# A change to a kernel

A Trainium2 kernel in raw Bass. Each change is traced through the code before it is run; then its result is given, and at the end why.

## The inputs

From the reference program:

~~~python
kernel_name = 'mk_decoder_preln_d1_seqx_r8_2d640b'
~~~

The reference program's inputs, by name, type and shape:

~~~text
x: float32 [8, 128, 512]
ctx_4096: float32 [8, 128, 512]
L0_attn_w_q: float32 [512, 4096]
L0_attn_w_k: float32 [512, 1024]
L0_attn_w_v: float32 [512, 1024]
L0_attn_w_o: float32 [4096, 512]
L0_ffn_gate_qweight: int32 [64, 1376]
L0_ffn_gate_scales: float16 [4, 1376]
L0_ffn_gate_zeros: int32 [4, 172]
L0_ffn_up_qweight: int32 [64, 1376]
L0_ffn_up_scales: float16 [4, 1376]
L0_ffn_up_zeros: int32 [4, 172]
L0_ffn_down_qweight: int32 [172, 512]
L0_ffn_down_scales: float16 [11, 512]
L0_ffn_down_zeros: int32 [11, 64]
~~~

## The kernel

This version passes the check below. Parts that the changes do not touch are left out, as marked.

~~~python
from contextlib import ExitStack
import numpy as np
import concourse.bass as bass
from concourse import mybir
ALU = mybir.AluOpType
ACT = mybir.ActivationFunctionType
AX_X = mybir.AxisListType.X
F32 = mybir.dt.float32
F32R = mybir.dt.float32r
F16 = mybir.dt.float16
I32 = mybir.dt.int32
I8 = mybir.dt.int8
P = 128
EPS = 1e-5
MASKED = -1e30
NIBBLES = 8
PRIME = 2
def decoder_kernel(nc, x, ctx_in, ctx_turned, w_q, w_k, w_v, w_o,
                   gate_q, gate_s, gate_z, up_q, up_s, up_z, down_q, down_s, down_z, out):
    NB, S, H = x.shape
    T = NB * S
    HC = H // P
    NG = w_k.shape[1] // P
    HG = w_q.shape[1] // w_k.shape[1]
    HALF = 512
    NH = T // HALF
    BH = HALF // S
    INTER = gate_q.shape[1]
    NT = (INTER + P - 1) // P
    SCALE = float(P) ** -0.5
    assert S == P and H == HALF and NH == 2 and HG == 4 and NG % 2 == 0
    HBLK = ["k", "v"] + [f"q{j}" for j in range(HG)]
    BLOCKS = [(u, 1) for u in HBLK] + [(u, 0) for u in HBLK]
    NBLK = len(BLOCKS)
    FILL = {0: [0, 1], 1: [2, 3], 2: [4], 3: [5], 4: [6], 5: [7], 6: [8], 7: [9], 8: [10], 9: [11]}
    TURN_V = {1: 1, 6: 0}
    SLOTS = NB + 2
    AT_NORM2, AT_SIM, AT_NORM3 = 3, 4, 6
    ALL_SLOTS = NB + AT_NORM3
    EARLY = 4
    STRIPS = 2 * HC + (NT + 1) // 2
    STEPS = 4
    STRIP_LOADS = 16 * 4
    assert STRIPS == 2 * (NG - 1) and 2 * H <= INTER and INTER % (2 * NIBBLES) == 0
    RING_GU, RING_D, RING_I, LAG = 4, 3, 3, 2
    SPLIT = {0: ["o0", "o1"], 1: ["o2", "o3"], 2: ["k"], 3: ["v"], 4: ["q0"], 5: ["q1"], 6: ["q2"], 7: ["q3"]}
    FIRST_UNITS = len(HBLK)
    UNITS = len(HBLK) + HG
    DEVIATIONS = [(0, 2), (2, 2), (4, 2), (6, 2)]
    WARM_FIRST, WARM_NEXT = 14, 3
    with ExitStack() as stack:
        def sem(name):
            return stack.enter_context(nc.semaphore(name))
        def allocator(scope):
            return lambda name, shape, dt=F32: scope.enter_context(nc.sbuf_tensor(name, shape, dt))
        sb = allocator(stack)
        xacc = sb("xacc", [P, NB, H])
# ... lines 58 to 67 left out
        gu_s = sb("gu_s", [P, 2, NT, HC])
        d_s = sb("d_s", [P, HC, NT])
        ident16 = sb("ident16", [P, P], F16)
        gw = sb("gw", [P, RING_GU, 2, HC, P], F32R)
# ... lines 72 to 88 left out
        sb = allocator(stack)
        cx = sb("cx", [P, NB, H])
        sb("behind_cx", [P, 3 * INTER + 2 * INTER // NIBBLES - NB * H], I32)
        psum = stack.enter_context(nc.psum_tensor("psum", [P, 8, HALF], F32))
        BK_S, BK_T, BK_PV, BK_O, BK_VT, BK_PROJ = 0, 2, 4, 6, 1, (3, 5)
        BK_XT, BK_XS, BK_XC, BK_FT = BK_VT, 7, 3, 5
        unpacked_w = nc.dram_tensor("unpacked_w", [STRIPS, P, INTER], F32)
# ... lines 96 to 123 left out
            ft_hi = sb("ft_hi", [P, HC, T], F32R)
            ft_lo = sb("ft_lo", [P, HC, T], F32R)
            f_g = sb("f_g", [P, 2, T])
            f_u = sb("f_u", [P, 2, T])
# ... lines 128 to 134 left out
            int_hi = sb("int_hi", [P, RING_I, T], F32R)
            int_lo = sb("int_lo", [P, RING_I, T], F32R)
            o_sum = sb("o_sum", [P, HC, T])
            o_part = sb("o_part", [P, 2, T])
            o16 = sb("o16", [P, HC, T], F16)
            y_part = sb("y_part", [P, 3, H])
        ld_x = [sem(f"ld_x{b}") for b in range(NB)]
        ld_w = {k: sem(f"ld_w{k}") for k in "qkvo"}
        ld_cx = sem("ld_cx")
        ld_cxt = sem("ld_cxt")
# ... lines 145 to 183 left out
        ld_gu = [sem(f"ld_gu{i}") for i in range(RING_GU)]
        ld_d = [sem(f"ld_d{i}") for i in range(RING_D)]
# ... lines 186 to 189 left out
        part_done = sem("part_done")
        act_out = sem("act_out")
        dve_out = sem("dve_out")
        silu_ready = sem("silu_ready")
        int_ready = sem("int_ready")
        inthi_ready = sem("inthi_ready")
        intlo_ready = sem("intlo_ready")
        o_summed = sem("o_summed")
        last_done = sem("last_done")
        last_part = sem("last_part")
        last_dve = sem("last_dve")
        last_pool = sem("last_pool")
        y_turned = sem("y_turned")
        y_copied = sem("y_copied")
        y_dve = sem("y_dve")
        y_pool = sem("y_pool")
        stored = sem("stored")
        FIRST_BLOCKS = len(HBLK)
        CTX_BLOCKS = NG * NBLK
        LAST = NG - 1
        ATT = NG * NB
        TILE_LOADS = 16 * 2
        GU = 2 * HC
        GU_AT = (0, 1, 2, 3, 5, 6, 8, 9)
        D_AT = (4, 10, 7, 11)
        ACT_AT = (0, 1, 4, 7)
        LAST_WINDOW = NT + LAG - 2
        def gu_at(n, k):
            return GU_AT[k] if n >= LAG else k if n else GU + k
        def d_at(c, j):
            return D_AT[j] if c + LAG < NT else j
        def length(n):
            return GU * (n < NT) + GU * (n == 0) + HC * (n >= LAG)
        def part_count(n, k):
            return sum(length(i) for i in range(n)) + k + 1
        def by_act(n, k):
            return k in (ACT_AT if LAG <= n < NT else (0, 1, GU, GU + 1) if n == 0 else (0, 1) if n < LAG else (0, 2))
        def copied(n, k):
            mine = by_act(n, k)
            count = sum(by_act(i, j) == mine for i in range(n + 1) for j in range(length(i) if i < n else k + 1))
            return act_out if mine else dve_out, count
        def part_ahead(n, k):
            return (n, k - HC) if k >= HC else (n - 1, k - HC + length(n - 1))
        FIRST_AT = {SLOTS + i: 2 * i for i in range(HC)}
        def part(w, k):
            return psum[0:w, 2 * (k % HC):2 * (k % HC) + NH, :].rearrange("p a b -> p (a b)")
        LAST_TURNS = [(0, 0), (0, 1), (0, 3), (0, 2), (1, 2), (1, 3)]
        LAST_POOL = (0, 1)
        Y_POOL = (1, 3, 6)
        def weight(unit, raw=False):
            kind, j = unit[0], int(unit[1:] or 0)
            if raw:
                return {"k": lambda: wk_raw[:], "v": lambda: wv_raw[:],
                        "q": lambda: wq_raw[:, :, j * P:(j + 1) * P], "o": lambda: wo_raw[:, j]}[kind]()
            return {"k": lambda: (wk_hi[:], wk_lo[:]), "v": lambda: (wv_hi[:], wv_lo[:]),
                    "q": lambda: (wq_hi[:, j], wq_lo[:, j]), "o": lambda: (wo_hi[:, j], wo_lo[:, j])}[kind]()
        def width(n):
            return min(P, INTER - n * P)
        block = stack.enter_context(nc.Block())
        @block.sync
        def _(sp):
# ... lines 251 to 254 left out
            def load_w(kind, g):
                dst, src = {
                    "q": (wq_raw, lambda: wq_v[:, :, g * HG * P:(g + 1) * HG * P]),
                    "k": (wk_raw, lambda: wk_v[:, :, g * P:(g + 1) * P]),
                    "v": (wv_raw, lambda: wv_v[:, :, g * P:(g + 1) * P]),
                    "o": (wo_raw, lambda: wo_v[:, g * HG:(g + 1) * HG, :]),
                }[kind]
                sp.dma_start(dst[:], src()).then_inc(ld_w[kind], 16)
            def load_strip(i):
                r = i % 2
# ... lines 265 to 285 left out
            def store_strip(i):
                n = INTER if i < 2 * HC else 2 * H
                sp.dma_start(unpacked_w[i, :, 0:n], u_q[:, i % 2, 0:n].bitcast(F32)).then_inc(st_u[i % 2], 16)
            def load_gate_up(n):
                c0, w = n * P, width(n)
                for m in range(2):
                    sp.dma_start(gw[:, n % RING_GU, m, :, 0:w].bitcast(F32),
                                 unpacked_w[m * HC:(m + 1) * HC, :, c0:c0 + w].rearrange("c p n -> p c n")
                                 ).then_inc(ld_gu[n % RING_GU], 16)
            def load_down(c):
                w = width(c)
                sp.dma_start(dw[0:w, c % RING_D, :].bitcast(F32),
                             unpacked_w[2 * HC + c // 2, 0:w, (c % 2) * H:(c % 2 + 1) * H]).then_inc(ld_d[c % RING_D], 16)
# ... lines 299 to 356 left out
        def _(pe):
            for s in (score_done, pt_done, pv_done, o_done):
                pe.sem_inc(s, PRIME)
            def passes(dst, a_hi, a_lo, b_hi, b_lo, start, stop):
                pe.matmul(dst, a_hi, b_hi, start=start, stop=False)
                pe.matmul(dst, a_hi, b_lo, start=False, stop=False)
                return pe.matmul(dst, a_lo, b_hi, start=False, stop=stop)
            def turn_tile(bank, src):
                for c in range(HC):
                    mm = pe.transpose(psum[:, bank, c * P:(c + 1) * P], src[:, c * P:(c + 1) * P], ident[:])
                return mm
            def project(unit, n, bank):
                hi, lo = weight(unit)
                cols = slice(n * HALF, (n + 1) * HALF)
                for c in range(HC):
                    mm = passes(psum[:, bank, :], hi[:, c, :], lo[:, c, :], xt_hi[:, c, cols],
                                xt_lo[:, c, cols], c == 0, c == HC - 1)
                mm.then_inc(proj_done, 1)
            def turn_v():
                for k in range(BH):
                    mm = pe.transpose(psum[:, BK_VT, k * P:(k + 1) * P], vt[:, k * P:(k + 1) * P], ident[:])
                mm.then_inc(vt_done, 1)
            def warm(n):
                for _ in range(n):
                    pe.matmul(psum[:, BK_S, 0:P], ident[:], ident[:], start=True, stop=True)
            def turn_first(b):
                pe.wait_ge(ln_ready[0], b + 1)
                if b >= 2:
                    pe.wait_ge(ln_lo[0], b - 1)
                turn_tile((BK_T, BK_VT)[b % 2], xn[:, b % 2, :]).then_inc(ln_turned[0], 1)
# ... lines 387 to 401 left out
            def out_heads(g, u):
                step = g * NB
                pe.wait_ge(atlo_ready, step + u + 1 + PRIME)
                pe.wait_ge(w_lo, g * UNITS + FIRST_UNITS + HG)
                pe.wait_ge(o_added, step + u + PRIME)
                for j in range(HG):
                    mm = passes(psum[:, BK_O, :], at_hi[:, u % 2, j, :], at_lo[:, u % 2, j, :],
                                wo_hi[:, j, :], wo_lo[:, j, :], j == 0, j == HG - 1)
                mm.then_inc(o_done, 1)
            def cross_scores(t):
                b = t - AT_SIM
                if 0 <= b < NB:
                    pe.wait_ge(ln_hi[1], b + 1)
                    pe.wait_ge(ld_cxt, 16 * 2)
                    if b >= 1:
                        pe.wait_ge(xs_exp, b)
                    for c in range(HC):
                        mm = pe.matmul(psum[:, BK_XS, 0:P], query_t[:, b % 2, c, :],
                                       cxt[:, c, b * P:(b + 1) * P], start=(c == 0), stop=(c == HC - 1))
                    mm.then_inc(xs_done, 1)
            def turn_queries(t):
                b = t - AT_NORM2
                if 0 <= b < NB:
                    pe.wait_ge(ln_ready[1], b + 1)
                    if b >= 1:
                        pe.wait_ge(ln_hi[1], b)
                    else:
                        pe.wait_ge(vt_lo, NG * NH)
                    turn_tile(BK_XT, xn[:, b % 2, :]).then_inc(ln_turned[1], 1)
            def cross_output(t):
                b = t - AT_SIM
                if 0 <= b < NB:
                    pe.wait_ge(xs_prob, b + 1)
                    pe.wait_ge(ld_cx, 16)
                    if b == 0:
                        pe.wait_ge(proj_out, CTX_BLOCKS)
                    else:
                        pe.wait_ge(x_added, b)
                    pe.matmul(psum[:, BK_XC, :], xprobs[:, b % 2, :], cx[:, b, :],
                              start=True, stop=True).then_inc(xc_done, 1)
            def turn_third(t):
                b = t - AT_NORM3
                if 0 <= b < NB:
                    pe.wait_ge(ln_ready[2], b + 1)
                    if b >= 1:
                        pe.wait_ge(ln_lo[2], b)
                    else:
                        pe.wait_ge(proj_out, CTX_BLOCKS)
                    turn_tile(BK_FT, xm[:, b % 2, :]).then_inc(ln_turned[2], 1)
# ... lines 451 to 503 left out
            def part_free(n, k):
                if (n, k) >= (0, HC):
                    done, count = copied(*part_ahead(n, k))
                    pe.wait_ge(done, count)
            def gate_up_half(n, c, m, k, h):
                w, r = width(n), n % RING_GU
                cols = slice(h * HALF, (h + 1) * HALF)
                dst = psum[0:w, 2 * (k % HC) + h, :]
                pe.matmul(dst, gw[:, r, m, c, 0:w], ft_hi[:, c, cols], start=True, stop=False)
                return pe.matmul(dst, gw[:, r, m, c, 0:w], ft_lo[:, c, cols], start=False, stop=True)
            def gate_up(n, c, m):
                k = gu_at(n, 2 * c + m)
                if c == 0 and m == 0:
                    pe.wait_ge(ld_gu[n % RING_GU], (n // RING_GU + 1) * TILE_LOADS)
                part_free(n, k)
                for h in range(NH):
                    mm = gate_up_half(n, c, m, k, h)
                mm.then_inc(part_done, 1)
            def first_half(k, h):
                if k >= HC:
                    done, count = copied(0, h * GU + k - HC)
                    pe.wait_ge(done, count)
                gate_up_half(0, k // 2, k % 2, k, h).then_inc(part_done, 1)
            def down_half(c, j, h, bank):
                w, r, i = width(c), c % RING_D, c % RING_I
                cols = slice(h * HALF, (h + 1) * HALF)
                weights = dw[0:w, r, j * P:(j + 1) * P]
                pe.matmul(psum[:, bank, :], weights, int_hi[0:w, i, cols], start=True, stop=False)
                return pe.matmul(psum[:, bank, :], weights, int_lo[0:w, i, cols], start=False, stop=True)
            def down(c, j):
                k = d_at(c, j)
                if j == 0:
                    pe.wait_ge(ld_d[c % RING_D], (c // RING_D + 1) * 16)
                    pe.wait_ge(intlo_ready, c + 1)
                part_free(c + LAG, k)
                for h in range(NH):
                    mm = down_half(c, j, h, 2 * (k % HC) + h)
                mm.then_inc(part_done, 1)
            for t in range(SLOTS, ALL_SLOTS):
                cross_scores(t)
                if t == SLOTS:
                    pe.wait_ge(ln_lo[2], BH)
                    pe.wait_ge(o_added, ATT + PRIME)
                    pe.wait_ge(ld_gu[0], TILE_LOADS)
                for m in range(2):
                    first_half(FIRST_AT[t] + m, 0)
# ... lines 550 to 556 left out
                for c in range(HC):
                    gate_up(n, c, 0)
                    gate_up(n, c, 1)
            for n in range(LAG, NT):
                gate_up(n, 0, 0)
                gate_up(n, 0, 1)
                gate_up(n, 1, 0)
# ... lines 564 to 569 left out
                gate_up(n, 3, 1)
                down(n - LAG, 1)
                down(n - LAG, 3)
            for j in range(HC):
                down(NT - LAG, j)
            pe.wait_ge(ld_d[(NT - 1) % RING_D], ((NT - 1) // RING_D + 1) * 16)
            pe.wait_ge(intlo_ready, NT)
            for h in range(NH):
                for j in range(HC):
                    bank = h * HC + j
                    done, count = copied(LAST_WINDOW, bank // 2)
                    pe.wait_ge(done, count)
                    down_half(NT - 1, j, h, bank).then_inc(last_done, 1)
            pe.wait_ge(scales_ready, 3)
            for b in range(NB):
                if b < BH:
                    pe.wait_ge(last_dve, HC)
                else:
                    pe.wait_ge(last_dve, len(LAST_TURNS))
                    pe.wait_ge(last_pool, len(LAST_POOL))
                for j in range(HC):
                    mm = pe.transpose(psum[:, b, :].bitcast(F16)[:, j * P:(j + 1) * P],
                                      o16[:, j, b * P:(b + 1) * P], ident16[:])
                mm.then_inc(y_turned, 1)
        @block.scalar
        def _(act):
            def split_first(unit):
                act.copy(weight(unit)[0], weight(unit, raw=True)).then_inc(w_hi, 1)
            def tile_first(b, k, hi, bank):
                act.wait_ge(ln_turned[k], b + 1)
                act.copy(hi[:, :, b * P:(b + 1) * P],
                         psum[:, bank, :].rearrange("p (c t) -> p c t", c=HC)).then_inc(ln_hi[k], 1)
            def project_out(unit, n, bank):
                cols = slice(n * HALF, (n + 1) * HALF)
                dst = vt[:] if unit == "v" else kt[:, cols] if unit == "k" else qt[:, int(unit[1:]), cols]
                if unit[0] == "q":
                    act.mul(dst, psum[:, bank, :], SCALE).then_inc(proj_out, 1)
                else:
                    act.copy(dst, psum[:, bank, :]).then_inc(proj_out, 1)
            def v_first(n):
                act.copy(v_hi[:, n * BH:(n + 1) * BH, :],
                         psum[:, BK_VT, :].rearrange("p (a b) -> p a b", a=BH)).then_inc(vt_hi, 1)
            def first_unit(i):
                act.wait_ge(ld_w[HBLK[i][0]], 16)
                split_first(HBLK[i])
            def normalise(b, k, dst):
                act.wait_ge(rstd_ready[k], b + 1)
                if b >= 2:
                    act.wait_ge(ln_turned[k], b - 1)
                act.activation(dst[:, b % 2, :], xacc[:, b, :], ACT.Identity, bias=shift[:, b:b + 1],
                               scale=rstd[:, b:b + 1]).then_inc(ln_ready[k], 1)
            def first_out(i):
                act.wait_ge(proj_done, i + 1)
                project_out(HBLK[i], 0, BK_PROJ[i % 2])
            def first_tile(b):
                tile_first(b, 0, xt_hi, (BK_T, BK_VT)[b % 2])
# ... lines 626 to 648 left out
            def third_norm(t):
                b = t - AT_NORM3
                if 0 <= b < NB:
                    normalise(b, 2, xm)
            def queries_out(t):
                b = t - AT_NORM2
                if 0 <= b < NB:
                    act.wait_ge(ln_turned[1], b + 1)
                    if b >= 2:
                        act.wait_ge(xs_done, b - 1)
                    act.mul(query_t[:, b % 2], psum[:, BK_XT, :].rearrange("p (c t) -> p c t", c=HC),
                            SCALE).then_inc(ln_hi[1], 1)
            def third(t):
                b = t - AT_NORM3
                if 0 <= b < NB:
                    tile_first(b, 2, ft_hi, BK_FT)
# ... lines 665 to 724 left out
            def first_first(m, h):
                cols = slice(h * HALF, (h + 1) * HALF)
                act.wait_ge(part_done, h * GU + m + 1)
                act.mul((f_g, f_u)[m][:, 0, cols], psum[:, 2 * m + h, :], gu_s[:, m, 0, 0:1]).then_inc(act_out, 1)
            for t in range(SLOTS, ALL_SLOTS):
                cross_exp(t)
# ... lines 731 to 738 left out
            first_first(1, 1)
            def part_first(n, m, dst):
                w = width(n)
                act.wait_ge(part_done, part_count(n, m))
                act.mul(dst[0:w, n % 2], part(w, m), gu_s[0:w, m, n, 0:1]).then_inc(act_out, 1)
            def inner_first(n):
                w = width(n)
                act.wait_ge(int_ready, n + 1)
                if n >= RING_I:
                    act.wait_ge(part_done, part_count(n - RING_I + LAG, length(n - RING_I + LAG) - 1))
                act.copy(int_hi[0:w, n % RING_I], f_u[0:w, n % 2]).then_inc(inthi_ready, 1)
            def down_part(c, j):
                k = d_at(c, j)
                act.wait_ge(part_done, part_count(c + LAG, k))
                if c >= 2:
                    act.wait_ge(o_summed, 2 * (c - 2) + j // 2 + 1)
                act.mul(o_sum[:, j] if c == 0 else o_part[:, j // 2], part(P, k),
                        d_s[:, j, c:c + 1]).then_inc(act_out, 1)
            for n in range(NT + LAG - 1):
                if 1 <= n < NT:
                    if n >= 2:
                        act.wait_ge(intlo_ready, n - 1)
                    part_first(n, 0, f_g)
                    part_first(n, 1, f_u)
                if 1 <= n <= NT:
                    inner_first(n - 1)
                if n >= LAG:
                    down_part(n - LAG, 0)
                if n >= LAG:
                    down_part(n - LAG, 2)
                if n < NT:
                    w = width(n)
                    done, count = copied(n, gu_at(n, GU - 2))
                    act.wait_ge(done, count)
                    act.activation(f_g[0:w, n % 2], f_g[0:w, n % 2], ACT.Silu).then_inc(silu_ready, 1)
            for i, j in enumerate(LAST_POOL):
                act.wait_ge(last_done, HC + j + 1)
                act.wait_ge(o_summed, 2 * (NT - 2) - 1 + i)
                act.mul(o_part[:, i, 0:HALF], psum[:, HC + j, :], d_s[:, j, NT - 1:NT]).then_inc(last_part, 1)
            for i, b in enumerate(Y_POOL):
                act.wait_ge(y_turned, b + 1)
                act.copy(y_part[:, i], psum[:, b, :].bitcast(F16)[:, 0:H]).then_inc(y_copied, 1)
        @block.gpsimd
        def _(pool):
            pool.memset(ident[:], 0.0).then_inc(consts_pool, 1)
# ... lines 784 to 794 left out
            def after(ins):
                steps[0] += 1
                ins.then_inc(rstd_step, 1)
                pool.wait_ge(rstd_step, steps[0])
            def inverse_deviation(b, k):
# ... lines 800 to 807 left out
                pool.tensor_scalar(shift[:, b:b + 1], meanvar[:, b, 0:1], r, -1.0, ALU.mult,
                                   ALU.mult).then_inc(rstd_ready[k], 1)
            def inverse_deviations(i):
                b, n = DEVIATIONS[i]
                v, r, w = vareps[:, b:b + n], rstd[:, b:b + n], newton[:, b:b + n]
                pool.wait_ge(var_ready[0], b + n)
                after(pool.tensor_scalar(v, meanvar[:, b:b + n, 1], EPS, 1.0, ALU.add, ALU.mult))
                after(pool.tensor_tensor(r, v, halfneg[:].to_broadcast([P, n]), ALU.pow))
                after(pool.tensor_tensor(w, r, r, ALU.mult))
                after(pool.tensor_tensor(w, w, v, ALU.mult))
                after(pool.tensor_scalar(w, w, -0.5, 1.5, ALU.mult, ALU.add))
                pool.tensor_tensor(r, r, w, ALU.mult).then_inc(rstd_ready[0], 1)
            def split_second(unit, count):
                hi, lo = weight(unit)
                pool.wait_ge(w_hi, count)
                pool.tensor_tensor(lo, weight(unit, raw=True), hi.bitcast(F32), ALU.subtract).then_inc(w_lo, 1)
# ... lines 824 to 846 left out
            def cross(t):
                b = t - AT_NORM3 + (1 if t <= SLOTS else 2)
                if 0 <= b < NB:
                    inverse_deviation(b, 2)
                b = t - AT_NORM2 + 1
                if 0 <= b < NB:
                    inverse_deviation(b, 1)
                if t == SLOTS:
                    inverse_deviation(t - AT_NORM3 + 2, 2)
# ... lines 856 to 858 left out
            for t in range(SLOTS, ALL_SLOTS):
                cross(t)
            def inner(n):
                w = width(n)
                done, count = copied(n, gu_at(n, GU - 1))
                pool.wait_ge(done, count)
                pool.wait_ge(silu_ready, n + 1)
                pool.tensor_tensor(f_u[0:w, n % 2], f_g[0:w, n % 2], f_u[0:w, n % 2], ALU.mult).then_inc(int_ready, 1)
            def inner_second(n):
                w = width(n)
                pool.wait_ge(inthi_ready, n + 1)
                pool.tensor_tensor(int_lo[0:w, n % RING_I], f_u[0:w, n % 2], int_hi[0:w, n % RING_I].bitcast(F32),
                                   ALU.subtract).then_inc(intlo_ready, 1)
            def down_sum(c, j):
                done, count = copied(c + LAG, d_at(c, j))
                pool.wait_ge(done, count)
                if c >= 2:
                    pool.wait_ge(o_summed, 2 * (c - 2) + j // 2 + 1)
                pool.tensor_tensor(o_sum[:, j], o_part[:, j // 2], o_sum[:, j], ALU.add).then_inc(o_summed, 1)
            for n in range(NT + LAG - 1):
                if n >= LAG + 1:
                    down_sum(n - LAG, 0)
                if n < NT - 1:
                    inner(n)
                if n >= LAG + 1:
                    down_sum(n - LAG, 2)
                if n < NT - 1:
                    inner_second(n)
            for i, j in enumerate(LAST_POOL):
                pool.wait_ge(last_part, i + 1)
                if j % 2:
                    done, count = copied(LAST_WINDOW, j)
                    pool.wait_ge(done, count)
                else:
                    pool.wait_ge(o_summed, 2 * (NT - 2) - 1 + j // 2)
                pool.tensor_tensor(o16[:, j, HALF:T], o_part[:, i, 0:HALF], o_sum[:, j, HALF:T],
                                   ALU.add).then_inc(last_pool, 1)
            for i, b in enumerate(Y_POOL):
                pool.wait_ge(y_copied, i + 1)
                pool.tensor_tensor(xacc[:, b, :], y_part[:, i], xacc[:, b, :], ALU.add).then_inc(y_pool, 1)
        @block.vector
        def _(dve):
# ... lines 901 to 903 left out
            def after(ins):
                steps[0] += 1
                ins.then_inc(stat_step, 1)
                dve.wait_ge(stat_step, steps[0])
            def count(b, k):
                after(dve.bn_stats(stats[:, b, :], xacc[:, b, :]))
                dve.bn_aggr(meanvar[:, b, :], stats[:, b, :]).then_inc(var_ready[k], 1)
            def tile_second(b, k, hi, lo, bank):
                dve.wait_ge(ln_hi[k], b + 1)
                cols = slice(b * P, (b + 1) * P)
                dve.tensor_tensor(lo[:, :, cols], psum[:, bank, :].rearrange("p (c t) -> p c t", c=HC),
                                  hi[:, :, cols].bitcast(F32), ALU.subtract).then_inc(ln_lo[k], 1)
            def first_norm(b):
                dve.wait_ge(rstd_ready[0], b // 2 + 1)
                if b >= 2:
                    dve.wait_ge(ln_turned[0], b - 1)
                dve.tensor_scalar(xn[:, b % 2, :], xacc[:, b, :], meanvar[:, b, 0:1], rstd[:, b:b + 1],
                                  ALU.subtract, ALU.mult).then_inc(ln_ready[0], 1)
            def first_count(b):
                dve.wait_ge(ld_x[b], 16)
                count(b, 0)
            def first_second(b):
                tile_second(b, 0, xt_hi, xt_lo, (BK_T, BK_VT)[b % 2])
# ... lines 927 to 943 left out
            def v_second(n):
                dve.tensor_tensor(v_lo[:, n * BH:(n + 1) * BH, :],
                                  psum[:, BK_VT, :].rearrange("p (a b) -> p a b", a=BH),
                                  v_hi[:, n * BH:(n + 1) * BH, :].bitcast(F32),
                                  ALU.subtract).then_inc(vt_lo, 1)
            dve.wait_ge(vt_hi, 1)
            v_second(0)
            def cross_max(t):
                b = t - AT_SIM
                if 0 <= b < NB:
                    r = slice(b % 2, b % 2 + 1)
                    dve.wait_ge(xs_done, b + 1)
                    dve.tensor_reduce(xneg[:, r], psum[:, BK_XS, 0:P], AX_X, ALU.max, negate=True).then_inc(xs_neg, 1)
            def cross_inverse(t):
                b = t - AT_SIM
                if 0 <= b < NB:
                    r = slice(b % 2, b % 2 + 1)
                    dve.wait_ge(xs_exp, b + 1)
                    dve.reciprocal(xinv[:, r], xsum[:, r]).then_inc(xs_inv, 1)
                    dve.wait_ge(xs_inv, b + 1)
                    dve.tensor_scalar(xprobs[:, b % 2, :], xprobs[:, b % 2, :], xinv[:, r], None,
                                      ALU.mult).then_inc(xs_prob, 1)
            def third_second(t):
                b = t - AT_NORM3
                if 0 <= b < NB:
                    tile_second(b, 2, ft_hi, ft_lo, BK_FT)
            def add_heads(g, u):
                dve.wait_ge(o_done, g * NB + u + 1 + PRIME)
                dve.tensor_tensor(xacc[:, u, :], psum[:, BK_O, :], xacc[:, u, :],
                                  ALU.add).then_inc(o_added, 1)
# ... lines 974 to 993 left out
            def add_and_count(g, u):
                add_heads(g, u)
                dve.wait_ge(o_added, g * NB + u + 1 + PRIME)
                count(u, 1)
            def cross_last(t):
                b = t - AT_NORM3 + 1
                if 0 <= b < NB:
                    dve.wait_ge(xc_done, b + 1)
                    dve.tensor_tensor(xacc[:, b, :], psum[:, BK_XC, :], xacc[:, b, :],
                                      ALU.add).then_inc(x_added, 1)
                    dve.wait_ge(x_added, b + 1)
                    count(b, 2)
# ... lines 1006 to 1063 left out
            def first_add(c, m, h):
                k = 2 * c + m
                cols = slice(h * HALF, (h + 1) * HALF)
                dst = (f_g, f_u)[m][:, 0, cols]
                dve.wait_ge(part_done, h * GU + k + 1)
                done, count = copied(0, h * GU + k - 2)
                dve.wait_ge(done, count)
                dve.scalar_tensor_tensor(dst, psum[:, 2 * (k % HC) + h, :], gu_s[:, m, 0, c:c + 1], dst,
                                         ALU.mult, ALU.add).then_inc(dve_out, 1)
            dve.wait_ge(scales_ready, 3)
            for t in range(SLOTS, ALL_SLOTS):
# ... lines 1075 to 1086 left out
            def part_add(n, c, m):
                w, k = width(n), gu_at(n, 2 * c + m)
                dst = (f_g, f_u)[m][0:w, n % 2]
                dve.wait_ge(part_done, part_count(n, k))
                done, count = copied(n, gu_at(n, 2 * (c - 1) + m))
                dve.wait_ge(done, count)
                dve.scalar_tensor_tensor(dst, part(w, k), gu_s[0:w, m, n, c:c + 1], dst,
                                         ALU.mult, ALU.add).then_inc(dve_out, 1)
            def down_add(c, j):
                k = d_at(c, j)
                dve.wait_ge(part_done, part_count(c + LAG, k))
                if c == 0:
                    dve.tensor_scalar(o_sum[:, j], part(P, k), d_s[:, j, c:c + 1], None, ALU.mult).then_inc(dve_out, 1)
                else:
                    done, count = copied(c + LAG - 1, d_at(c - 1, j))
                    dve.wait_ge(done, count)
                    dve.scalar_tensor_tensor(o_sum[:, j], part(P, k), d_s[:, j, c:c + 1], o_sum[:, j],
                                             ALU.mult, ALU.add).then_inc(dve_out, 1)
            for n in range(1, NT):
                for c in range(1, HC):
                    part_add(n, c, 0)
                    part_add(n, c, 1)
                if n == NT - 1:
                    w = width(n)
                    done, count = copied(n, gu_at(n, GU - 1))
                    dve.wait_ge(done, count)
                    dve.wait_ge(silu_ready, NT)
                    dve.tensor_tensor(f_u[0:w, n % 2], f_g[0:w, n % 2], f_u[0:w, n % 2], ALU.mult).then_inc(int_ready, 1)
                if n >= LAG:
                    down_add(n - LAG, 1)
                    down_add(n - LAG, 3)
            n, w = NT - 1, width(NT - 1)
            dve.wait_ge(inthi_ready, NT)
            dve.wait_ge(intlo_ready, NT - 1)
            dve.tensor_tensor(int_lo[0:w, n % RING_I], f_u[0:w, n % 2], int_hi[0:w, n % RING_I].bitcast(F32),
                              ALU.subtract).then_inc(intlo_ready, 1)
            down_add(NT - LAG, 1)
            down_add(NT - LAG, 3)
            for h, j in LAST_TURNS:
                cols = slice(h * HALF, (h + 1) * HALF)
                dve.wait_ge(last_done, h * HC + j + 1)
                if j % 2:
                    done, count = copied(LAST_WINDOW, j)
                    dve.wait_ge(done, count)
                else:
                    dve.wait_ge(o_summed, 2 * (NT - 2) - 1 + j // 2)
                dve.scalar_tensor_tensor(o16[:, j, cols], psum[:, h * HC + j, :], d_s[:, j, NT - 1:NT],
                                         o_sum[:, j, cols], ALU.mult, ALU.add).then_inc(last_dve, 1)
            for b in range(NB):
                if b not in Y_POOL:
                    dve.wait_ge(y_turned, b + 1)
                    dve.tensor_tensor(xacc[:, b, :], psum[:, b, :].bitcast(F16)[:, 0:H], xacc[:, b, :],
                                      ALU.add).then_inc(y_dve, 1)
def columns(a):
    rows, n = a.shape
    a = np.pad(a, ((0, 0), (0, -n % P)))
    return a.reshape(rows, -1, P).transpose(2, 1, 0)
_INS = ["x", "ctx_4096", "ctx_turned", "L0_attn_w_q", "L0_attn_w_k", "L0_attn_w_v", "L0_attn_w_o",
# ... lines 1145 to 1147 left out
def kernel(**inputs):
# ... lines 1149 to 1152 left out
    for name in _INS:
# ... lines 1154 to 1162 left out
        args.append(nc.dram_tensor(f"in_{name}", a.shape, mybir.dt.from_np(a.dtype), kind="ExternalInput").ap())
    shape = inputs["x"].shape
    args.append(nc.dram_tensor("out_0", shape, F32, kind="ExternalOutput").ap())
# ... lines 1166 to 1169 left out
~~~

## The check

Each version is built for the chip and then run in the instruction-level simulator with its race detector on. The run must end, and the outputs must be finite and agree with the reference within bounds. A version can fail by a data race, a semaphore race, a deadlock, NaN or inf, wrong values, a read of memory that it has not written, or a refusal by the build. The simulator fills memory that was never written with NaN and refuses most reads of bytes that still belong to an earlier tile.

## Change 1, to the kernel above

~~~diff
--- before.py
+++ after.py
@@ -138,6 +138,7 @@
             o_part = sb("o_part", [P, 2, T])
             o16 = sb("o16", [P, HC, T], F16)
             y_part = sb("y_part", [P, 3, H])
+            last_part = sb("last_part", [P, NH, HALF])
         ld_x = [sem(f"ld_x{b}") for b in range(NB)]
         ld_w = {k: sem(f"ld_w{k}") for k in "qkvo"}
         ld_cx = sem("ld_cx")
@@ -196,9 +197,14 @@
         intlo_ready = sem("intlo_ready")
         o_summed = sem("o_summed")
         last_done = sem("last_done")
-        last_part = sem("last_part")
+        last_act = sem("last_act")
         last_dve = sem("last_dve")
-        last_pool = sem("last_pool")
+        last_silu = sem("last_silu")
+        last_inner = [sem(f"last_inner{h}") for h in range(NH)]
+        last_hi = sem("last_hi")
+        last_lo = [sem(f"last_lo{h}") for h in range(NH)]
+        last_summed = sem("last_summed")
+        last_closed = sem("last_closed")
         y_turned = sem("y_turned")
         y_copied = sem("y_copied")
         y_dve = sem("y_dve")
@@ -213,7 +219,6 @@
         GU_AT = (0, 1, 2, 3, 5, 6, 8, 9)
         D_AT = (4, 10, 7, 11)
         ACT_AT = (0, 1, 4, 7)
-        LAST_WINDOW = NT + LAG - 2
         def gu_at(n, k):
             return GU_AT[k] if n >= LAG else k if n else GU + k
         def d_at(c, j):
@@ -222,6 +227,8 @@
             return GU * (n < NT) + GU * (n == 0) + HC * (n >= LAG)
         def part_count(n, k):
             return sum(length(i) for i in range(n)) + k + 1
+        def window_end(n):
+            return part_count(n, length(n) - 1)
         def by_act(n, k):
             return k in (ACT_AT if LAG <= n < NT else (0, 1, GU, GU + 1) if n == 0 else (0, 1) if n < LAG else (0, 2))
         def copied(n, k):
@@ -233,8 +240,21 @@
         FIRST_AT = {SLOTS + i: 2 * i for i in range(HC)}
         def part(w, k):
             return psum[0:w, 2 * (k % HC):2 * (k % HC) + NH, :].rearrange("p a b -> p (a b)")
-        LAST_TURNS = [(0, 0), (0, 1), (0, 3), (0, 2), (1, 2), (1, 3)]
-        LAST_POOL = (0, 1)
+        FULL = NT - 1
+        def gu_last(h, k):
+            return (0, 12)[h] + k
+        def d_last(c, h, j):
+            return {NT - 3: (8, 24), NT - 2: (20, 32), NT - 1: (28, 36)}[c][h] + j
+        LAST_ACT = {gu_last(h, k) for h in range(NH) for k in range(2)} | {
+            d_last(c, h, j) for c in (NT - 3, NT - 2) for h in range(NH) for j in (0, 2)} | {
+            d_last(NT - 1, h, 0) for h in range(NH)}
+        def last_copied(i):
+            mine = i in LAST_ACT
+            return last_act if mine else last_dve, sum((j in LAST_ACT) == mine for j in range(i + 1))
+        def last_sum_count(c, h, j):
+            return {(NT - 3, 0): 0, (NT - 2, 0): 2, (NT - 3, 1): 4, (NT - 2, 1): 6}[c, h] + j // 2 + 1
+        def half(h):
+            return slice(h * HALF, (h + 1) * HALF)
         Y_POOL = (1, 3, 6)
         def weight(unit, raw=False):
             kind, j = unit[0], int(unit[1:] or 0)
@@ -557,7 +577,7 @@
                 for c in range(HC):
                     gate_up(n, c, 0)
                     gate_up(n, c, 1)
-            for n in range(LAG, NT):
+            for n in range(LAG, FULL):
                 gate_up(n, 0, 0)
                 gate_up(n, 0, 1)
                 gate_up(n, 1, 0)
@@ -570,27 +590,52 @@
                 gate_up(n, 3, 1)
                 down(n - LAG, 1)
                 down(n - LAG, 3)
-            for j in range(HC):
-                down(NT - LAG, j)
-            pe.wait_ge(ld_d[(NT - 1) % RING_D], ((NT - 1) // RING_D + 1) * 16)
-            pe.wait_ge(intlo_ready, NT)
-            for h in range(NH):
+            def last_free(i):
+                done, count = last_copied(i - NB) if i >= NB else copied(FULL - 1, GU + i // 2)
+                pe.wait_ge(done, count)
+            def last_gate_up(h):
+                for k in range(GU):
+                    i = gu_last(h, k)
+                    last_free(i)
+                    c, m, w, r = k // 2, k % 2, width(FULL), FULL % RING_GU
+                    dst = psum[0:w, i % NB, :]
+                    pe.matmul(dst, gw[:, r, m, c, 0:w], ft_hi[:, c, half(h)], start=True, stop=False)
+                    pe.matmul(dst, gw[:, r, m, c, 0:w], ft_lo[:, c, half(h)], start=False,
+                              stop=True).then_inc(last_done, 1)
+            def last_down(c, h):
                 for j in range(HC):
-                    bank = h * HC + j
-                    done, count = copied(LAST_WINDOW, bank // 2)
-                    pe.wait_ge(done, count)
-                    down_half(NT - 1, j, h, bank).then_inc(last_done, 1)
+                    i = d_last(c, h, j)
+                    last_free(i)
+                    down_half(c, j, h, i % NB).then_inc(last_done, 1)
+            def turn_last(h):
+                pe.wait_ge(last_closed, h + 1)
+                done, count = last_copied(d_last(NT - 1, h, HC - 1))
+                pe.wait_ge(done, count)
+                for b in range(h * BH, (h + 1) * BH):
+                    bank = (b + 4) % NB
+                    for j in range(HC):
+                        mm = pe.transpose(psum[:, bank, :].bitcast(F16)[:, j * P:(j + 1) * P],
+                                          o16[:, j, b * P:(b + 1) * P], ident16[:])
+                    mm.then_inc(y_turned, 1)
+            pe.wait_ge(ld_gu[FULL % RING_GU], (FULL // RING_GU + 1) * TILE_LOADS)
+            last_gate_up(0)
+            for c in (NT - 3, NT - 2, NT - 1):
+                pe.wait_ge(ld_d[c % RING_D], (c // RING_D + 1) * 16)
+                if c == NT - 3:
+                    pe.wait_ge(intlo_ready, c + 1)
+            last_down(NT - 3, 0)
+            last_gate_up(1)
+            pe.wait_ge(intlo_ready, NT - 1)
+            last_down(NT - 2, 0)
+            last_down(NT - 3, 1)
+            pe.wait_ge(last_lo[0], 1)
+            last_down(NT - 1, 0)
+            last_down(NT - 2, 1)
             pe.wait_ge(scales_ready, 3)
-            for b in range(NB):
-                if b < BH:
-                    pe.wait_ge(last_dve, HC)
-                else:
-                    pe.wait_ge(last_dve, len(LAST_TURNS))
-                    pe.wait_ge(last_pool, len(LAST_POOL))
-                for j in range(HC):
-                    mm = pe.transpose(psum[:, b, :].bitcast(F16)[:, j * P:(j + 1) * P],
-                                      o16[:, j, b * P:(b + 1) * P], ident16[:])
-                mm.then_inc(y_turned, 1)
+            turn_last(0)
+            pe.wait_ge(last_lo[1], 1)
+            last_down(NT - 1, 1)
+            turn_last(1)
         @block.scalar
         def _(act):
             def split_first(unit):
@@ -754,30 +799,64 @@
                     act.wait_ge(o_summed, 2 * (c - 2) + j // 2 + 1)
                 act.mul(o_sum[:, j] if c == 0 else o_part[:, j // 2], part(P, k),
                         d_s[:, j, c:c + 1]).then_inc(act_out, 1)
-            for n in range(NT + LAG - 1):
-                if 1 <= n < NT:
+            for n in range(FULL):
+                if n >= 1:
                     if n >= 2:
                         act.wait_ge(intlo_ready, n - 1)
                     part_first(n, 0, f_g)
                     part_first(n, 1, f_u)
-                if 1 <= n <= NT:
                     inner_first(n - 1)
                 if n >= LAG:
                     down_part(n - LAG, 0)
-                if n >= LAG:
                     down_part(n - LAG, 2)
-                if n < NT:
-                    w = width(n)
-                    done, count = copied(n, gu_at(n, GU - 2))
-                    act.wait_ge(done, count)
-                    act.activation(f_g[0:w, n % 2], f_g[0:w, n % 2], ACT.Silu).then_inc(silu_ready, 1)
-            for i, j in enumerate(LAST_POOL):
-                act.wait_ge(last_done, HC + j + 1)
-                act.wait_ge(o_summed, 2 * (NT - 2) - 1 + i)
-                act.mul(o_part[:, i, 0:HALF], psum[:, HC + j, :], d_s[:, j, NT - 1:NT]).then_inc(last_part, 1)
+                w = width(n)
+                done, count = copied(n, gu_at(n, GU - 2))
+                act.wait_ge(done, count)
+                act.activation(f_g[0:w, n % 2], f_g[0:w, n % 2], ACT.Silu).then_inc(silu_ready, 1)
+            n, w, r = FULL, width(FULL), FULL % 2
+            def last_first(h):
+                for m in range(2):
+                    i = gu_last(h, m)
+                    act.wait_ge(last_done, i + 1)
+                    act.mul((f_g, f_u)[m][0:w, r, half(h)], psum[0:w, i % NB, :], gu_s[0:w, m, n, 0:1]).then_inc(last_act, 1)
+            def last_down_part(c, h):
+                for j in (0, 2):
+                    i = d_last(c, h, j)
+                    act.wait_ge(last_done, i + 1)
+                    if c == NT - 3:
+                        act.wait_ge(o_summed, 2 * (c - 2) + j // 2 + 1)
+                    else:
+                        act.wait_ge(last_summed, last_sum_count(c - 1, h, j))
+                    act.mul(o_part[:, j // 2, half(h)], psum[:, i % NB, :], d_s[:, j, c:c + 1]).then_inc(last_act, 1)
+            def last_silu_half(h):
+                done, count = last_copied(gu_last(h, GU - 2))
+                act.wait_ge(done, count)
+                act.activation(f_g[0:w, r, half(h)], f_g[0:w, r, half(h)], ACT.Silu).then_inc(last_silu, 1)
+            def last_inner_first(h):
+                act.wait_ge(last_inner[h], 1)
+                act.copy(int_hi[0:w, n % RING_I, half(h)], f_u[0:w, r, half(h)]).then_inc(last_hi, 1)
+            def last_close_part(h):
+                i = d_last(NT - 1, h, 0)
+                act.wait_ge(last_done, i + 1)
+                act.mul(last_part[:, h], psum[:, i % NB, :], d_s[:, 0, NT - 1:NT]).then_inc(last_act, 1)
+            act.wait_ge(intlo_ready, n - 1)
+            act.wait_ge(part_done, window_end(n - RING_I + LAG))
+            last_first(0)
+            inner_first(n - 1)
+            last_down_part(NT - 3, 0)
+            last_silu_half(0)
+            last_first(1)
+            last_inner_first(0)
+            last_down_part(NT - 2, 0)
+            last_silu_half(1)
+            last_down_part(NT - 3, 1)
+            last_inner_first(1)
+            last_close_part(0)
+            last_down_part(NT - 2, 1)
+            last_close_part(1)
             for i, b in enumerate(Y_POOL):
                 act.wait_ge(y_turned, b + 1)
-                act.copy(y_part[:, i], psum[:, b, :].bitcast(F16)[:, 0:H]).then_inc(y_copied, 1)
+                act.copy(y_part[:, i], psum[:, (b + 4) % NB, :].bitcast(F16)[:, 0:H]).then_inc(y_copied, 1)
         @block.gpsimd
         def _(pool):
             pool.memset(ident[:], 0.0).then_inc(consts_pool, 1)
@@ -875,24 +954,43 @@
                 if c >= 2:
                     pool.wait_ge(o_summed, 2 * (c - 2) + j // 2 + 1)
                 pool.tensor_tensor(o_sum[:, j], o_part[:, j // 2], o_sum[:, j], ALU.add).then_inc(o_summed, 1)
-            for n in range(NT + LAG - 1):
+            for n in range(FULL):
                 if n >= LAG + 1:
                     down_sum(n - LAG, 0)
-                if n < NT - 1:
-                    inner(n)
+                inner(n)
                 if n >= LAG + 1:
                     down_sum(n - LAG, 2)
-                if n < NT - 1:
-                    inner_second(n)
-            for i, j in enumerate(LAST_POOL):
-                pool.wait_ge(last_part, i + 1)
-                if j % 2:
-                    done, count = copied(LAST_WINDOW, j)
+                inner_second(n)
+            def last_down_sum(c, h):
+                for j in (0, 2):
+                    done, count = last_copied(d_last(c, h, j))
                     pool.wait_ge(done, count)
-                else:
-                    pool.wait_ge(o_summed, 2 * (NT - 2) - 1 + j // 2)
-                pool.tensor_tensor(o16[:, j, HALF:T], o_part[:, i, 0:HALF], o_sum[:, j, HALF:T],
-                                   ALU.add).then_inc(last_pool, 1)
+                    if c == NT - 3:
+                        pool.wait_ge(o_summed, 2 * (c - 2) + j // 2 + 1)
+                    else:
+                        pool.wait_ge(last_summed, last_sum_count(c - 1, h, j))
+                    pool.tensor_tensor(o_sum[:, j, half(h)], o_part[:, j // 2, half(h)], o_sum[:, j, half(h)],
+                                       ALU.add).then_inc(last_summed, 1)
+            def last_close(h):
+                done, count = last_copied(d_last(NT - 1, h, 0))
+                pool.wait_ge(done, count)
+                pool.wait_ge(last_summed, last_sum_count(NT - 2, h, 0))
+                pool.tensor_tensor(o16[:, 0, half(h)], last_part[:, h], o_sum[:, 0, half(h)], ALU.add).then_inc(last_closed, 1)
+            n, w, r = FULL, width(FULL), FULL % 2
+            last_down_sum(NT - 3, 0)
+            done, count = last_copied(gu_last(0, GU - 1))
+            pool.wait_ge(done, count)
+            pool.wait_ge(last_silu, 1)
+            pool.tensor_tensor(f_u[0:w, r, half(0)], f_g[0:w, r, half(0)], f_u[0:w, r, half(0)],
+                               ALU.mult).then_inc(last_inner[0], 1)
+            pool.wait_ge(last_hi, 1)
+            pool.tensor_tensor(int_lo[0:w, n % RING_I, half(0)], f_u[0:w, r, half(0)],
+                               int_hi[0:w, n % RING_I, half(0)].bitcast(F32), ALU.subtract).then_inc(last_lo[0], 1)
+            last_down_sum(NT - 2, 0)
+            last_down_sum(NT - 3, 1)
+            last_close(0)
+            last_down_sum(NT - 2, 1)
+            last_close(1)
             for i, b in enumerate(Y_POOL):
                 pool.wait_ge(y_copied, i + 1)
                 pool.tensor_tensor(xacc[:, b, :], y_part[:, i], xacc[:, b, :], ALU.add).then_inc(y_pool, 1)
@@ -1102,41 +1200,67 @@
                     dve.wait_ge(done, count)
                     dve.scalar_tensor_tensor(o_sum[:, j], part(P, k), d_s[:, j, c:c + 1], o_sum[:, j],
                                              ALU.mult, ALU.add).then_inc(dve_out, 1)
-            for n in range(1, NT):
+            for n in range(1, FULL):
                 for c in range(1, HC):
                     part_add(n, c, 0)
                     part_add(n, c, 1)
-                if n == NT - 1:
-                    w = width(n)
-                    done, count = copied(n, gu_at(n, GU - 1))
-                    dve.wait_ge(done, count)
-                    dve.wait_ge(silu_ready, NT)
-                    dve.tensor_tensor(f_u[0:w, n % 2], f_g[0:w, n % 2], f_u[0:w, n % 2], ALU.mult).then_inc(int_ready, 1)
                 if n >= LAG:
                     down_add(n - LAG, 1)
                     down_add(n - LAG, 3)
-            n, w = NT - 1, width(NT - 1)
-            dve.wait_ge(inthi_ready, NT)
-            dve.wait_ge(intlo_ready, NT - 1)
-            dve.tensor_tensor(int_lo[0:w, n % RING_I], f_u[0:w, n % 2], int_hi[0:w, n % RING_I].bitcast(F32),
-                              ALU.subtract).then_inc(intlo_ready, 1)
-            down_add(NT - LAG, 1)
-            down_add(NT - LAG, 3)
-            for h, j in LAST_TURNS:
-                cols = slice(h * HALF, (h + 1) * HALF)
-                dve.wait_ge(last_done, h * HC + j + 1)
-                if j % 2:
-                    done, count = copied(LAST_WINDOW, j)
+            n, w, r = FULL, width(FULL), FULL % 2
+            def last_add(h):
+                for k in range(2, GU):
+                    c, m = divmod(k, 2)
+                    i = gu_last(h, k)
+                    dst = (f_g, f_u)[m][0:w, r, half(h)]
+                    dve.wait_ge(last_done, i + 1)
+                    done, count = last_copied(gu_last(h, k - 2))
                     dve.wait_ge(done, count)
-                else:
-                    dve.wait_ge(o_summed, 2 * (NT - 2) - 1 + j // 2)
-                dve.scalar_tensor_tensor(o16[:, j, cols], psum[:, h * HC + j, :], d_s[:, j, NT - 1:NT],
-                                         o_sum[:, j, cols], ALU.mult, ALU.add).then_inc(last_dve, 1)
-            for b in range(NB):
-                if b not in Y_POOL:
-                    dve.wait_ge(y_turned, b + 1)
-                    dve.tensor_tensor(xacc[:, b, :], psum[:, b, :].bitcast(F16)[:, 0:H], xacc[:, b, :],
-                                      ALU.add).then_inc(y_dve, 1)
+                    dve.scalar_tensor_tensor(dst, psum[0:w, i % NB, :], gu_s[0:w, m, n, c:c + 1], dst,
+                                             ALU.mult, ALU.add).then_inc(last_dve, 1)
+            def last_down_add(c, h):
+                for j in (1, 3):
+                    i = d_last(c, h, j)
+                    dve.wait_ge(last_done, i + 1)
+                    done, count = copied(c + LAG - 1, d_at(c - 1, j)) if c == NT - 3 else last_copied(d_last(c - 1, h, j))
+                    dve.wait_ge(done, count)
+                    dve.scalar_tensor_tensor(o_sum[:, j, half(h)], psum[:, i % NB, :], d_s[:, j, c:c + 1],
+                                             o_sum[:, j, half(h)], ALU.mult, ALU.add).then_inc(last_dve, 1)
+            def last_close(h):
+                for j in range(1, HC):
+                    i = d_last(NT - 1, h, j)
+                    dve.wait_ge(last_done, i + 1)
+                    if j % 2:
+                        done, count = last_copied(d_last(NT - 2, h, j))
+                        dve.wait_ge(done, count)
+                    else:
+                        dve.wait_ge(last_summed, last_sum_count(NT - 2, h, j))
+                    dve.scalar_tensor_tensor(o16[:, j, half(h)], psum[:, i % NB, :], d_s[:, j, NT - 1:NT],
+                                             o_sum[:, j, half(h)], ALU.mult, ALU.add).then_inc(last_dve, 1)
+            def y_add(b):
+                dve.wait_ge(y_turned, b + 1)
+                dve.tensor_tensor(xacc[:, b, :], psum[:, (b + 4) % NB, :].bitcast(F16)[:, 0:H], xacc[:, b, :],
+                                  ALU.add).then_inc(y_dve, 1)
+            last_add(0)
+            last_down_add(NT - 3, 0)
+            last_add(1)
+            last_down_add(NT - 2, 0)
+            done, count = last_copied(gu_last(1, GU - 1))
+            dve.wait_ge(done, count)
+            dve.wait_ge(last_silu, 2)
+            dve.tensor_tensor(f_u[0:w, r, half(1)], f_g[0:w, r, half(1)], f_u[0:w, r, half(1)],
+                              ALU.mult).then_inc(last_inner[1], 1)
+            last_down_add(NT - 3, 1)
+            dve.wait_ge(last_hi, 2)
+            dve.tensor_tensor(int_lo[0:w, n % RING_I, half(1)], f_u[0:w, r, half(1)],
+                              int_hi[0:w, n % RING_I, half(1)].bitcast(F32), ALU.subtract).then_inc(last_lo[1], 1)
+            last_close(0)
+            last_down_add(NT - 2, 1)
+            y_add(0)
+            y_add(2)
+            last_close(1)
+            for b in (4, 5, 7):
+                y_add(b)
 def columns(a):
     rows, n = a.shape
     a = np.pad(a, ((0, 0), (0, -n % P)))
~~~

### Trace

1. Hunks in order.
- SBUF `last_part` [P, 2, 512] fp32 is added (4 KiB per partition).
- Semaphores `last_part` and `last_pool` go. `last_act`, `last_silu`, `last_inner[2]`, `last_hi`, `last_lo[2]`, `last_summed` and `last_closed` come.
- `LAST_WINDOW`, `LAST_TURNS` and `LAST_POOL` go. `window_end`, `gu_last`, `d_last`, `LAST_ACT`, `last_copied`, `last_sum_count` and `half` come.
- PE: full windows stop at NT-2. The tail runs 40 half-tiles on banks `i % NB`, with `turn_last(0)` between items 35 and 36.
- ACT, Pool, DVE: the tail is rewritten per half. The y reads move to bank `(b + 4) % NB`.

2. Names. `last_part` is now only a tensor, and no printed line still increments or waits on it as a semaphore. In the vector body, `done, count = ...` rebinds the function `count`, but every printed call of `count(b, k)` sits in functions run before the tail. No name fault shows. The space total cannot be formed, because many allocations are left out; 4 KiB is small growth.

3. Numbering. PE order is gate/up half 0 = 0..7, down NT-3 half 0 = 8..11, gate/up half 1 = 12..19, down NT-2 half 0 = 20..23, down NT-3 half 1 = 24..27, down NT-1 half 0 = 28..31, down NT-2 half 1 = 32..35, `turn_last(0)`, down NT-1 half 1 = 36..39, `turn_last(1)`. Each item increments `last_done` once, so item i is finished at i+1. The Trainium skill's TensorE page says matmuls complete in program order, so that count is sound.

4. Do the two copy counters follow index order? ACT increments `last_act` for 0,1; 8,10; 12,13; 20,22; 24,26; 28; 32,34; 36, which is exactly sorted `LAST_ACT` (14 items). DVE increments `last_dve` for 2..7; 9,11; 14..19; 21,23; 25,27; 29,30,31; 33,35; 37,38,39. These are the other 26 items in order. `last_copied` therefore names the right increment each time.

5. Entry into the tail. Item i < 8 waits on `copied(FULL - 1, GU + i // 2)`. Window NT-2 has positions 0..11, and positions 8..11 lie on bank pairs 0-1, 2-3, 4-5, 6-7. Item 5 on bank 5 waits for position 10, whose pair is 4-5. `by_act` assigns all four to DVE, which handles 8, 9, then 10, 11 in that order. The entry is ordered.

6. Slot reuse in SBUF. `last_first(0)` overwrites `f_g`/`f_u` slot (NT-1)%2, last used by tile NT-3. `intlo_ready >= NT-2` covers tiles 0..NT-3, so that read is over. `int_hi` slot (NT-1)%3 was read by down NT-4 in window NT-2, and `act.wait_ge(part_done, window_end(n - RING_I + LAG))` is window NT-2. Both are closed.

7. Partial sums. Pool order is (NT-3,0), (NT-2,0), (NT-3,1), (NT-2,1), matching bases 0, 2, 4, 6 in `last_sum_count`. ACT rewrites `o_part` half 0 for NT-2 only after `last_summed` reaches 1 (j=0) and 2 (j=2). For c = NT-3 the wait is `o_summed` at 2(NT-5)+j//2+1, the sum of tile NT-4, since sums begin at tile 1. Those counts agree.

8. Could the engines lock? DVE forms `f_u` half 1 after item 19 and `last_silu` 2. ACT reaches `last_silu_half(1)` after items 20 and 22, which need only `last_lo`-free PE work and `last_summed` 1, 2. ACT's `last_inner_first(0)` needs Pool's `last_inner[0]`, which follows `last_silu` 1. DVE's half-1 `int_lo` waits for `last_hi` 2, given by ACT after items 24 and 26. PE's `turn_last(0)` waits for `last_closed` 1 and item 31, and neither needs item 36. No cycle appears.

9. PSUM banks around `turn_last(0)`. It waits for `last_copied(31)` and `last_closed`. Blocks b = 0..3 go to `(b + 4) % NB`, banks 4, 5, 6, 7. Their previous users are items 28..31. Item 28 was copied by ACT into `last_part` before Pool's `last_close(0)` could run, and 29..31 are covered by the DVE count. The transposes themselves start on free banks.

10. What writes those banks next? Question: does item 36 wait for the y readers of banks 4..7? Item 36 = `d_last(NT - 1, 1, 0)` has bank 36 % 8 = 4, item 37 bank 5, item 38 bank 6, item 39 bank 7. `last_free(36)` gives `last_copied(28)`, item 37 gives 29, item 38 gives 30 and item 39 gives 31. All four were met before `turn_last(0)` started. The only further wait between is `pe.wait_ge(last_lo[1], 1)`, and DVE issues that increment before `last_close(0)`, hence before any y read. PE never waits on `y_dve`, `y_copied` or `y_pool` in the printed lines of this tail.

11. The readers. DVE's `y_add(0)` waits for `y_turned >= 1` and reads bank 4; `y_add(2)` waits for 3 and reads bank 6. Nothing orders either before the `start=True` matmuls of items 36 and 38. ACT is worse: its copies for b = 1 (bank 5) and b = 3 (bank 7) come after `last_close_part(1)`, which waits for `last_done >= 37`. Item 36 must therefore be complete before ACT reads bank 5, while item 37 is already free to write bank 5. If item 37 or 39 lands first, the y values are down-projection partial sums read as fp16. Conversely, `last_done` cannot show that the transposes were read. The PSUM page of the Trainium skill also makes a TensorE write beside a DVE or ACT access to one bank and quadrant a collision.

12. The remaining place: `turn_last(1)` uses banks 0..3, last written by items 32..35. It waits for item 39 on DVE, and DVE handled 33 and 35 earlier; ACT's 32 and 34 precede its item 36, covered through `last_closed` 2. That one is ordered.

13. Weighing: no build refusal or lock is visible, and the indexing and sums hold. The fault is the reuse of banks 4..7 by items 36..39 while the y reads of blocks 0..3 are unordered against them. It exists on every schedule, since no semaphore chain links the reads to the writes. Wrong y values would follow too, but the race detector should report the unordered PSUM access first. The forecast is a data race.

Verdict before the run: it fails with a data race (chance of passing: 3 in 100).

### Result

The version failed with a data race.

~~~text
PsumBankConflict: PSUM bank conflict (core 0): DVE READ(psum) and the earlier PE WRITE(psum) both use PSUM bank 4, partitions 0-31, and nothing orders them: the earlier instruction is PE instruction #3388 and engine DVE is only synchronized with PE instructions through #3374.
Prior Instruction I-2254 :  PE Matmult out=[dt.float32@psum_set+2048:[[4096, 128], [1, 512]]] in=[dt.float32r@int_lo_set+1536:[[3072, 96], [1, 512]], dt.float32r@dw_set+512:[[1536, 96], [1, 128]]] start_tensor_calc=False stop_tensor_calc=True tile_size=(128, 128) tile_position=(0, 0)  update:S[last_done]++1
Current Instruction I-4319 : DVE TensorTensor wait:S[y_turned]>=1 out=[dt.float32@xacc_set:[[4096, 128], [1, 512]]] in=[dt.float16@psum_set+4096:[[8192, 128], [1, 512]], dt.float32@xacc_set:[[4096, 128], [1, 512]]] op=AluOpType.add  update:S[y_dve]++1
~~~

## Trying a fix

Steps 10 and 11 found this fault. Item 36 is the earlier PE WRITE, #3388, on bank 4; `y_add(0)` is the DVE READ, covered through #3374 by `y_turned`. Moving items 36 to 39 to banks 0 to 3, behind copies 32 to 35, keeps `turn_last(0)` early.

~~~diff
--- before.py
+++ after.py
@@ -252,4 +252,6 @@
             mine = i in LAST_ACT
             return last_act if mine else last_dve, sum((j in LAST_ACT) == mine for j in range(i + 1))
+        def last_bank(i):
+            return (i + HC * (i >= d_last(NT - 1, 1, 0))) % NB
         def last_sum_count(c, h, j):
             return {(NT - 3, 0): 0, (NT - 2, 0): 2, (NT - 3, 1): 4, (NT - 2, 1): 6}[c, h] + j // 2 + 1
@@ -592,5 +594,6 @@
                 down(n - LAG, 3)
             def last_free(i):
-                done, count = last_copied(i - NB) if i >= NB else copied(FULL - 1, GU + i // 2)
+                ahead = i - (HC if i >= d_last(NT - 1, 1, 0) else NB)
+                done, count = last_copied(ahead) if ahead >= 0 else copied(FULL - 1, GU + i // 2)
                 pe.wait_ge(done, count)
             def last_gate_up(h):
@@ -607,5 +610,5 @@
                     i = d_last(c, h, j)
                     last_free(i)
-                    down_half(c, j, h, i % NB).then_inc(last_done, 1)
+                    down_half(c, j, h, last_bank(i)).then_inc(last_done, 1)
             def turn_last(h):
                 pe.wait_ge(last_closed, h + 1)
@@ -839,5 +842,5 @@
                 i = d_last(NT - 1, h, 0)
                 act.wait_ge(last_done, i + 1)
-                act.mul(last_part[:, h], psum[:, i % NB, :], d_s[:, 0, NT - 1:NT]).then_inc(last_act, 1)
+                act.mul(last_part[:, h], psum[:, last_bank(i), :], d_s[:, 0, NT - 1:NT]).then_inc(last_act, 1)
             act.wait_ge(intlo_ready, n - 1)
             act.wait_ge(part_done, window_end(n - RING_I + LAG))
@@ -1236,5 +1239,5 @@
                     else:
                         dve.wait_ge(last_summed, last_sum_count(NT - 2, h, j))
-                    dve.scalar_tensor_tensor(o16[:, j, half(h)], psum[:, i % NB, :], d_s[:, j, NT - 1:NT],
+                    dve.scalar_tensor_tensor(o16[:, j, half(h)], psum[:, last_bank(i), :], d_s[:, j, NT - 1:NT],
                                              o_sum[:, j, half(h)], ALU.mult, ALU.add).then_inc(last_dve, 1)
             def y_add(b):
~~~

Banks 4 to 7 are not written after `turn_last(0)`, so all four y reads are safe. Items 36 to 39 wait for copies 32 to 35, which ACT and DVE issue before any y read and before the closing of half 1, so no cycle arises. `turn_last(1)` already waits for `last_closed` 2 and copy 39. Counts and space stay unchanged. The risk left is a fault hidden behind the first, likely in the left-out stores. Chance of passing: 88 in 100.

The patched version passed the check.

The pass confirms that no access in the tail is left unordered for the detector and that the waits on copies 32 to 35 close no cycle; it was not run on a chip. The patch cures the fault: the y reads of blocks 0 to 3 keep banks that PE no longer writes. It gives up the eight-item distance for items 36 to 39, which wait on copies four items back. The early `turn_last(0)` stays, and no other place needs mending.

## Why change 1 failed

The deciding rule is that two engines' accesses to one PSUM bank and quadrant must be ordered, a TensorE write and a VectorE or ScalarE read included. It comes from the check's message and from the PSUM page of the Trainium skill.

The earlier passing kernel was protected because its transposes came after every down matmul, each block in its own bank, so no matmul followed the y reads.

On a chip. By that page, accesses that overlap in time end in status 1004 and can give wrong data (not run).

The trace in hindsight. The forecast was right, and steps 10 and 11 decided it. Recounted, the 14 ACT and 26 DVE items, the `last_summed` bases and the bank numbers hold. The failing run settles the read of bank 4 only. The same hazard at banks 5 to 7, including ACT's reads of banks 5 and 7, follows from the code but was not reported; the patched version has none of it. The wrong y values forecast in steps 11 and 13 are not shown by either run.

To carry over. When transposes move ahead of later matmuls in a PSUM bank rotation, check that each later writer of a bank is ordered, directly or through other waits, after the reader of the transposed data, not just after the bank's user before the transposes.
